# A change to a kernel

A Trainium2 kernel in Tile for eight cores. Each change is traced through the code before it is run; then its result is given, and at the end why.

## The inputs

From the reference program:

~~~python
kernel_name = 'mk_macaron_d1_jaxref_r4_16d556'
_drawn_inputs = setup_float32
def setup_float32(seed: int=0):
    np.random.seed(seed)
    _w = jnp.asarray
    def _L0_attn_setup():
        import jax, jax.numpy as jnp
        import numpy as np
        import math
        B, T, D, H = (2, 512, 256, 16)
        DH = D // H
        def rotate_half(x):
            x1 = x[..., ::2]
            x2 = x[..., 1::2]
            return jnp.stack((-x2, x1), axis=-1).reshape(x.shape)
        key = jax.random.key(0)
        k1, k2, k3 = jax.random.split(key, 3)
        x = jax.random.normal(k1, (B, T, D), dtype=jnp.float32)
        Wqkv = jax.random.normal(k2, (3 * D, D), dtype=jnp.float32) * (1.0 / math.sqrt(D))
        Wo = jax.random.normal(k3, (D, D), dtype=jnp.float32) * (1.0 / math.sqrt(D))
        return {'x': x, 'Wqkv': Wqkv, 'Wo': Wo}
    _L0_attn_in = _L0_attn_setup()
    def _L0_ffn_setup():
        import jax, jax.numpy as jnp
        import numpy as np
        TOP_K = 2
        key = jax.random.key(0)
        ks = jax.random.split(key, 6)
        B, S, D, E = (8, 1024, 256, 8)
        s = 1.0 / np.sqrt(D)
        return {'x': jax.random.normal(ks[0], (B, S, D), dtype=jnp.float32), 'Wr': jax.random.normal(ks[1], (D, E), dtype=jnp.float32) * s, 'br': jnp.zeros((E,), dtype=jnp.float32), 'W1': jax.random.normal(ks[2], (E, D, D), dtype=jnp.float32) * s, 'b1': jnp.zeros((E, D), dtype=jnp.float32), 'W2': jax.random.normal(ks[3], (E, D, D), dtype=jnp.float32) * s, 'b2': jnp.zeros((E, D), dtype=jnp.float32)}
    _L0_ffn_in = _L0_ffn_setup()
    _d = {'L0_attn_x': _L0_attn_in['x'], 'L0_attn_Wqkv': _L0_attn_in['Wqkv'], 'L0_attn_Wo': _L0_attn_in['Wo'], 'L0_ffn_Wr': _L0_ffn_in['Wr'], 'L0_ffn_br': _L0_ffn_in['br'], 'L0_ffn_W1': _L0_ffn_in['W1'], 'L0_ffn_b1': _L0_ffn_in['b1'], 'L0_ffn_W2': _L0_ffn_in['W2'], 'L0_ffn_b2': _L0_ffn_in['b2']}
    _x0 = _d['L0_attn_x']
    _d['L0_attn_x'] = jax.random.normal(jax.random.fold_in(jax.random.key(0), 1), (32, 512, 256), dtype=_x0.dtype)
    del _x0
    return _d
def setup_float32(seed=0):
    import zlib
    import numpy as np
    out = dict(_drawn_inputs(seed))
    spreads = {'L0_ffn_br': (0.0, 0.1), 'L0_ffn_b1': (0.0, 0.1), 'L0_ffn_b2': (0.0, 0.1)}
    factors = {}
    for name, (base, spread) in spreads.items():
        noise = np.random.default_rng([zlib.crc32(name.encode()), seed]).standard_normal(out[name].shape)
        drawn = base * np.exp(spread * noise) if base else spread * noise
        out[name] = jnp.asarray(drawn.astype(out[name].dtype))
    for name, factor in factors.items():
        out[name] = (out[name] * factor).astype(out[name].dtype)
    return out
def setup_inputs():
    return {k: jnp.asarray(v).astype(jnp.bfloat16) for k, v in setup_float32(0).items()}
~~~

## The kernel

This version passes the check below.

~~~python
import itertools
import math
import numpy as np
from concourse import bass, bass_isa, mybir
from concourse.libnrt import PhysicalAddress, get_dma_mask_from_physical, logical_to_physical_core_id
BF = mybir.dt.bfloat16
F32 = mybir.dt.float32
U32 = mybir.dt.uint32
ALU = mybir.AluOpType
ACTF = mybir.ActivationFunctionType
ENG = mybir.EngineType
NB = 4
EPS = 1e-5
SAFE = 1e30
def input_shard_spec():
    return {"L0_attn_x": (("core_a", "core_b", "hbm"), None, None)}
def kernel(tc, ins, outs):
    nc = tc.nc
    out = outs[0]
    x = ins["L0_attn_x"]
    Wqkv, Wo = ins["L0_attn_Wqkv"], ins["L0_attn_Wo"]
    Wr, br = ins["L0_ffn_Wr"], ins["L0_ffn_br"]
    W1, b1, W2, b2 = ins["L0_ffn_W1"], ins["L0_ffn_b1"], ins["L0_ffn_W2"], ins["L0_ffn_b2"]
    import ml_dtypes
    pos = np.arange(512, dtype=np.float64)
    freqs = np.exp(-math.log(10000.0) * np.arange(0, 16, 2) / 16.0)
    rowf = freqs[(np.arange(128) % 16) // 2]
    ang = rowf[:, None] * pos[None, :]
    sign = np.where(np.arange(128) % 2 == 0, -1.0, 1.0)[:, None]
    cs = np.concatenate([np.cos(ang), np.sin(ang) * sign], axis=1).astype(ml_dtypes.bfloat16)
    cs_d = nc.inline_tensor(cs, name="rope_cs")
    ident_d = nc.inline_tensor(np.eye(128).astype(ml_dtypes.bfloat16), name="ident_bf16")
    par = ((np.arange(128) % 32) // 16)[:, None]
    hm_d = nc.inline_tensor(np.concatenate([par == 0, par == 1], axis=1).astype(np.float32), name="head_mask")
    iota_d = nc.inline_tensor(np.tile(np.arange(8, dtype=np.float32), (4, 1)), name="iota8")
    from contextlib import ExitStack
    with ExitStack() as es:
        pool = lambda name, bufs, **kw: es.enter_context(tc.sbuf_pool(name=name, bufs=bufs, **kw))
        cst = pool("cst", 1)
        PIECES = [(0, 0, 4), (1, 0, 4), (2, 0, 4), (3, 0, 2), (3, 2, 2)]
        land = [
            nc.dram_tensor(f"land{i}", (7, n * 128, 256), BF, kind="Internal") for i, (_, _, n) in enumerate(PIECES)
        ]
        lands = [l[:, :, :] for l in land]
        cc = es.enter_context(tc.collective(replica_groups=[list(range(8))], shared_outs=lands, sems=len(PIECES)))
        work = pool("work", 2)
        small = pool("small", 4)
        epool = pool("ep", 16)
        ps = es.enter_context(tc.psum_pool(name="ps", bufs=1))
        def mm_ps(shape, dt, name):
            return ps.tile(shape, dt, name=name, tag="aux", bufs=2)
        x0r = cst.tile([4, 256], BF, name="x0r")
        nc.sync.dma_start(out=x0r[:], in_=x[:, 0, :])
        ident = cst.tile([128, 128], BF, name="ident")
        nc.scalar.dma_start(out=ident[:], in_=ident_d[:, :])
        wr_sb = cst.tile([128, 2, 8], BF, name="wr_sb")
        nc.scalar.dma_start(out=wr_sb[:], in_=Wr[:, :].rearrange("(k p) e -> p k e", p=128))
        br_sb = cst.tile([4, 8], BF, name="br_sb")
        nc.gpsimd.dma_start(out=br_sb[:], in_=br[None, :].to_broadcast([4, 8]))
        iota8 = cst.tile([4, 8], F32, name="iota8")
        nc.gpsimd.dma_start(out=iota8[:], in_=iota_d[:, :])
        xs = []
        for b in range(NB):
            t = cst.tile([128, 4, 256], BF, name=f"x{b}")
            nc.sync.dma_start(out=t[:], in_=x[b, :, :].rearrange("(t p) d -> p t d", p=128))
            xs.append(t)
        b1_sb = cst.tile([8, 256], BF, name="b1_sb")
        nc.gpsimd.dma_start(out=b1_sb[:], in_=b1[:, :])
        hm_sb = cst.tile([128, 2], F32, name="hm_sb")
        nc.gpsimd.dma_start(out=hm_sb[:], in_=hm_d[:, :])
        wqkv_r = cst.tile([128, 6, 256], BF, name="wqkv_r")
        nc.scalar.dma_start(out=wqkv_r[:], in_=Wqkv[:, :].rearrange("(m p) d -> p m d", p=128))
        wo_r = cst.tile([128, 2, 256], BF, name="wo_r")
        nc.scalar.dma_start(out=wo_r[:], in_=Wo[:, :].rearrange("(m p) d -> p m d", p=128))
        cs_sb = cst.tile([128, 2, 512], BF, name="cs_sb")
        nc.scalar.dma_start(out=cs_sb[:], in_=cs_d[:, :].rearrange("p (c t) -> p c t", c=2))
        euler = cst.tile([128, 1], F32, name="euler")
        nc.vector.memset(euler[:], math.e)
        ones1 = cst.tile([128, 1], F32, name="ones1")
        nc.vector.memset(ones1[:], 1.0)
        onesf = cst.tile([128, 128], F32, name="onesf")
        nc.vector.memset(onesf[:], 1.0 / 256.0)
        b2_sb = cst.tile([128, 256], BF, name="b2_sb")
        nc.vector.memset(b2_sb[:], 0.0)
        nc.gpsimd.dma_start(out=b2_sb[0:8, :], in_=b2[:, :])
        ohbs = []
        for i in range(2):
            t = cst.tile([128, 4, 128], BF, name=f"ohb{i}")
            nc.vector.memset(t[:], 0.0)
            ohbs.append(t)
        mhalf = cst.tile([128, 4], F32, name="mhalf")
        nc.vector.memset(mhalf[:], -0.5)
        warm = cst.tile([128, 4], F32, name="warm")
        nc.scalar.activation(out=warm[:], in_=mhalf[:], func=ACTF.Gelu)
        VS = []
        for i in range(NB):
            t = cst.tile([128, 4, 16, 17], BF, name=f"vs{i}")
            nc.vector.memset(t[:, :, :, 16:17], 1.0)
            VS.append(t)
        def rstd_of(var, n):
            ve = small.tile([128, n], F32, name="ve")
            nc.vector.tensor_scalar(out=ve[:], in0=var, scalar1=EPS, scalar2=None, op0=ALU.add)
            r = small.tile([128, n], F32, name="rs")
            nc.gpsimd.tensor_tensor(out=r[:], in0=ve[:], in1=mhalf[:, 0:n], op=ALU.pow)
            return r
        def split_hl(src, shape, name):
            hl = small.tile([128, 2] + shape, BF, name=name)
            nc.vector.tensor_copy(out=hl[:, 0], in_=src)
            nc.vector.tensor_tensor(out=hl[:, 1], in0=src, in1=hl[:, 0], op=ALU.subtract)
            return hl
        def ln_fm_pre(xf):
            cat = small.tile([128, 2, 8], F32, name="cat")
            nc.vector.tensor_copy(out=cat[:, :, 0:4], in_=xf[:])
            nc.vector.tensor_tensor(out=cat[:, :, 4:8], in0=xf[:], in1=xf[:], op=ALU.mult)
            return cat
        def ln_fm_a(xf, cat):
            p = mm_ps([128, 8], F32, "t0p")
            for k in range(2):
                nc.tensor.matmul(p[:], lhsT=onesf[:], rhs=cat[:, k, :], start=k == 0, stop=k == 1)
            mq = small.tile([128, 8], F32, name="mq")
            nc.vector.tensor_copy(out=mq[:], in_=p[:])
            var = small.tile([128, 4], F32, name="var")
            nc.vector.tensor_tensor(out=var[:], in0=mq[:, 0:4], in1=mq[:, 0:4], op=ALU.mult)
            nc.vector.tensor_tensor(out=var[:], in0=mq[:, 4:8], in1=var[:], op=ALU.subtract)
            nc.vector.tensor_scalar(out=var[:], in0=var[:], scalar1=0.0, scalar2=EPS, op0=ALU.max, op1=ALU.add)
            r = small.tile([128, 4], F32, name="rs")
            nc.gpsimd.tensor_tensor(out=r[:], in0=var[:], in1=mhalf[:, 0:4], op=ALU.pow)
            xn = small.tile([128, 2, 4], F32, name="xn0")
            nc.vector.tensor_tensor(
                out=xn[:], in0=xf[:], in1=mq[:, 0:4].unsqueeze(1).to_broadcast([128, 2, 4]), op=ALU.subtract
            )
            return xn, r
        def ln_fm_b(xn, r):
            nc.vector.tensor_tensor(
                out=xn[:], in0=xn[:], in1=r[:].unsqueeze(1).to_broadcast([128, 2, 4]), op=ALU.mult
            )
            return split_hl(xn[:], [2, 4], "xnhl")
        def route_logits(hl, tag):
            p = mm_ps([4, 8], F32, "lgp")
            i = 0
            for k in range(2):
                for q in range(2):
                    nc.tensor.matmul(p[:], lhsT=hl[:, q, k, :], rhs=wr_sb[:, k, :], start=i == 0, stop=i == 3)
                    i += 1
            lg = small.tile([4, 8], F32, name="lg")
            nc.vector.tensor_tensor(out=lg[:], in0=p[:], in1=br_sb[:], op=ALU.add)
            m8 = small.tile([4, 8], F32, name="m8")
            nc.vector.max(out=m8[:], in_=lg[:])
            idx = cst.tile([4, 8], U32, name=f"idx{tag}")
            nc.vector.max_index(out=idx[:], in_max=m8[:], in_values=lg[:])
            return idx
        def fetch(idx, b, w1t, w2t):
            for e in range(2):
                w1t[b, e] = wexp.tile([128, 2, 256], BF, name=f"w1_{b}{e}")
                w2t[b, e] = wexp.tile([128, 2, 256], BF, name=f"w2_{b}{e}")
            ei = [nc.sync.value_load(idx[b : b + 1, e : e + 1], min_val=0, max_val=7) for e in range(2)]
            for src, dst in ((W1, w1t), (W2, w2t)):
                for e in range(2):
                    nc.sync.dma_start(
                        out=dst[b, e][:],
                        in_=src[bass.ds(ei[e], 1), :, :].rearrange("o (k p) f -> p (o k) f", p=128),
                    )
        def onehot(idx):
            idf = small.tile([4, 8], F32, name="idf")
            nc.vector.tensor_copy(out=idf[:], in_=idx[:])
            oh = small.tile([4, 2, 8], BF, name="oh")
            for e in range(2):
                nc.vector.tensor_scalar(
                    out=oh[:, e, :], in0=iota8[:], scalar1=idf[:, e : e + 1], scalar2=None, op0=ALU.is_equal
                )
            return oh
        def onehot_T(oh):
            pt = mm_ps([8, 2, 4], BF, "ohp")
            for e in range(2):
                nc.tensor.transpose(pt[:, e, :], oh[:, e, :], ident[0:4, 0:4])
            ohT = small.tile([8, 2, 4], BF, name="ohT")
            nc.vector.tensor_copy(out=ohT[:], in_=pt[:])
            return ohT
        def bias_select(ohT, tag):
            pb = mm_ps([128, 2, 2, 4], F32, "b1p")
            for ec in range(2):
                nc.tensor.matmul(
                    pb[:, ec], lhsT=b1_sb[:, ec * 128 : ec * 128 + 128], rhs=ohT[:], start=True, stop=True
                )
            b1s = cst.tile([128, 2, 2, 4], F32, name=f"b1s{tag}")
            nc.vector.tensor_copy(out=b1s[:], in_=pb[:])
            ohs = small.tile([8, 4], F32, name="ohs")
            nc.vector.tensor_tensor(out=ohs[:], in0=ohT[:, 0, :], in1=ohT[:, 1, :], op=ALU.add)
            nc.vector.tensor_copy(out=ohbs[tag][0:8], in_=ohs[:].unsqueeze(2).to_broadcast([8, 4, 128]))
            return b1s, ohbs[tag]
        wexp = pool("wexp", 1)
        def ln_sums(src, ts):
            n = len(ts)
            st = small.tile([128, n, 6], F32, name="st")
            mv = small.tile([128, n, 2], F32, name="mv")
            for i, t in enumerate(ts):
                nc.vector.bn_stats(out=st[:, i, :], in_=src[:, t, :])
            for i in range(n):
                nc.vector.bn_aggr(out=mv[:, i, :], in_=st[:, i, :])
            return mv, rstd_of(mv[:, :, 1], n)
        def ln_scale(src, ts, mv, r, act=False, xn=None):
            n = len(ts)
            if xn is None:
                xn = work.tile([128, n, 256], BF, name="xn", bufs=3)
            if act:
                nb = small.tile([128, n], F32, name="nb")
                nc.vector.scalar_tensor_tensor(
                    out=nb[:], in0=mv[:, :, 0], scalar=-1.0, in1=r[:], op0=ALU.mult, op1=ALU.mult
                )
            for i, t in enumerate(ts):
                if act:
                    nc.scalar.activation(
                        out=xn[:, i, :], in_=src[:, t, :], func=ACTF.Identity, bias=nb[:, i : i + 1],
                        scale=r[:, i : i + 1],
                    )
                else:
                    nc.vector.tensor_scalar(
                        out=xn[:, i, :], in0=src[:, t, :], scalar1=mv[:, i, 0:1], scalar2=r[:, i : i + 1],
                        op0=ALU.subtract, op1=ALU.mult,
                    )
            return xn
        def ln_stats(src, ts, xn=None):
            return ln_scale(src, ts, *ln_sums(src, ts), xn=xn)
        evac = lambda: tc.high_priority(offset=400)
        def copy(act, out, in_):
            if act:
                nc.scalar.copy(out=out, in_=in_)
            else:
                nc.vector.tensor_copy(out=out, in_=in_)
        def to_T(xn, n, name, act=False, xT=None):
            p = mm_ps([128, 2, n * 128], BF, "tp")
            for t in range(n):
                for k in range(2):
                    nc.tensor.transpose(
                        p[:, k, t * 128 : t * 128 + 128], xn[:, t, k * 128 : k * 128 + 128], ident[:]
                    )
            if xT is None:
                xT = work.tile([128, 2, n * 128], BF, name=name)
            with evac():
                copy(act, xT[:], p[:])
            return xT
        def ffn_h(b, xT, n, r, hT, e):
            p = ps.tile([128, 2, 512], F32, name="sc", tag="sc", bufs=3)
            for ec in range(2):
                for k in range(2):
                    nc.tensor.matmul(
                        p[:, ec, 0 : n * 128], lhsT=r[0][b, e][:, k, ec * 128 : ec * 128 + 128], rhs=xT[:, k, :],
                        start=k == 0, stop=k == 1,
                    )
            for ec in range(2):
                nc.scalar.activation(
                    out=hT[:, e * 2 + ec, :], in_=p[:, ec, 0 : n * 128], func=ACTF.Gelu,
                    bias=r[2][:, ec, e, b : b + 1],
                )
        def ffn_o(b, hT, src, dst, ts, tp, r):
            p = mm_ps([128, 2, 256], F32, "fo")
            for tt in range(2):
                t = tp * 2 + tt
                nc.tensor.matmul(p[:, tt, :], lhsT=r[3][:, b, :], rhs=b2_sb[:], start=True, stop=False)
                for e in range(2):
                    for ec in range(2):
                        nc.tensor.matmul(
                            p[:, tt, :], lhsT=hT[:, e * 2 + ec, t * 128 : t * 128 + 128],
                            rhs=r[1][b, e][:, ec, :], start=False, stop=e == 1 and ec == 1,
                        )
            d0 = ts[0] + tp * 2
            with evac():
                nc.vector.scalar_tensor_tensor(
                    out=dst[:, d0 : d0 + 2, :], in0=p[:], scalar=0.25, in1=src[:, tp * 2 : tp * 2 + 2, :],
                    op0=ALU.mult, op1=ALU.add,
                )
        t0 = {}
        def token0_hidden():
            w1t, w2t, b1s = r1[0], r1[1], r1[2]
            p = mm_ps([128, 4, 2, 2], F32, "h0p")
            for b in range(NB):
                for e in range(2):
                    for ec in range(2):
                        i = 0
                        for k in range(2):
                            for q in range(2):
                                nc.tensor.matmul(
                                    p[:, b, e, ec : ec + 1], lhsT=w1t[b, e][:, k, ec * 128 : ec * 128 + 128],
                                    rhs=hl1[:, q, k, b : b + 1], start=i == 0, stop=i == 3,
                                )
                                i += 1
            h0 = small.tile([128, 4, 2, 2], F32, name="h0")
            nc.vector.tensor_tensor(out=h0[:], in0=p[:], in1=b1s[:].rearrange("p c e b -> p b e c"), op=ALU.add)
            g0 = small.tile([128, 16], F32, name="g0")
            nc.scalar.activation(out=g0[:], in_=h0[:].rearrange("p b e c -> p (b e c)"), func=ACTF.Gelu)
            t0["ghl"] = split_hl(g0[:], [16], "ghl")
        def proj_fm(w, off, hl, name):
            p = mm_ps([128, 2, 4], F32, name)
            for vt in range(2):
                i = 0
                for k in range(2):
                    for q in range(2):
                        nc.tensor.matmul(
                            p[:, vt, :], lhsT=w[:, k, off + vt * 128 : off + 128 + vt * 128], rhs=hl[:, q, k, :],
                            start=i == 0, stop=i == 3,
                        )
                        i += 1
            return p
        def token0_gen():
            p = mm_ps([128, 2, 4], F32, "o0p")
            w2t, ohb, ghl = r1[1], r1[3], t0["ghl"]
            o0 = small.tile([128, 2, 4], F32, name="o0")
            for fc in range(2):
                for b in range(NB):
                    o = p[:, fc, b : b + 1]
                    nc.tensor.matmul(
                        o, lhsT=b2_sb[:, fc * 128 : fc * 128 + 128], rhs=ohb[:, b, 0:1], start=True, stop=False
                    )
                    for e in range(2):
                        for ec in range(2):
                            for q in range(2):
                                c = b * 4 + e * 2 + ec
                                nc.tensor.matmul(
                                    o, lhsT=w2t[b, e][:, ec, fc * 128 : fc * 128 + 128], rhs=ghl[:, q, c : c + 1],
                                    start=False, stop=e == 1 and ec == 1 and q == 1,
                                )
                nc.vector.tensor_copy(out=o0[:, fc, :], in_=p[:, fc, :])
                if fc == 0:
                    yield
            x01 = small.tile([128, 2, 4], F32, name="x01")
            nc.vector.scalar_tensor_tensor(
                out=x01[:], in0=o0[:], scalar=0.25, in1=x0f[:], op0=ALU.mult, op1=ALU.add
            )
            cat = ln_fm_pre(x01)
            yield
            hl = ln_fm_b(*ln_fm_a(x01, cat))
            yield
            p = proj_fm(wT, 512, hl, "v0p")
            v0 = small.tile([128, 2, 4], F32, name="v0")
            nc.vector.tensor_copy(out=v0[:], in_=p[:])
            vhl = split_hl(v0[:], [2, 4], "vhl")
            yield
            p = proj_fm(woT, 0, vhl, "w0p")
            x02 = small.tile([128, 2, 4], F32, name="x02")
            nc.vector.tensor_tensor(out=x02[:], in0=p[:], in1=x01[:], op=ALU.add)
            cat = ln_fm_pre(x02)
            yield
            hl2 = ln_fm_b(*ln_fm_a(x02, cat))
            yield
            t0["idx"] = route_logits(hl2, 1)
            oh = onehot(t0["idx"])
            yield
            ohT = onehot_T(oh)
            yield
            t0["r2"] = ({}, {}) + bias_select(ohT, 1)
            yield
        def qkv_gen(b, state):
            xn = ln_stats(x1s[b], range(4))
            vs = VS[b]
            yield
            xT = to_T(xn, 4, "xTq", b == 0)
            yield
            for i in (1, 0):
                raw = work.tile([128, 2, 512], BF, name="raw")
                for m in range(2):
                    p = mm_ps([128, 512], F32, "qk")
                    for k in range(2):
                        c = i * 256 + m * 128
                        nc.tensor.matmul(
                            p[:], lhsT=wT[:, k, c : c + 128], rhs=xT[:, k, :], start=k == 0, stop=k == 1
                        )
                    with evac():
                        copy(b == 0, raw[:, m, :], p[:])
                    if m == 0:
                        yield
                swp = work.tile([128, 2, 512], BF, name="swp")
                nc.sync.dma_start(out=swp[0:128:2], in_=raw[1:128:2])
                nc.sync.dma_start(out=swp[1:128:2], in_=raw[0:128:2])
                t1 = work.tile([128, 2, 512], BF, name="t1", bufs=1)
                nc.vector.tensor_tensor(
                    out=t1[:], in0=raw[:], in1=cs_sb[:, 0:1, :].to_broadcast([128, 2, 512]), op=ALU.mult
                )
                t2 = work.tile([128, 2, 512], BF, name="t2", bufs=1)
                (nc.gpsimd if b and not i else nc.vector).tensor_tensor(
                    out=t2[:], in0=swp[:], in1=cs_sb[:, 1:2, :].to_broadcast([128, 2, 512]), op=ALU.mult
                )
                rot = work.tile([128, 2, 512], BF, name=("qT", "kT")[i], bufs=(4, 2)[i])
                nc.vector.tensor_tensor(out=rot[:], in0=t1[:], in1=t2[:], op=ALU.add)
                if i == 0:
                    state["q"] = rot
                else:
                    state["k"] = []
                    for par in range(2):
                        kp = work.tile([128, 2, 512], BF, name=f"k{par}", bufs=4)
                        nc.vector.tensor_scalar(
                            out=kp[:], in0=rot[:], scalar1=hm_sb[:, par : par + 1], scalar2=None, op0=ALU.mult
                        )
                        state["k"].append(kp)
                yield
            for tp in range(2):
                p = mm_ps([128, 2, 256], F32, "v")
                for tt in range(2):
                    t = tp * 2 + tt
                    for k in range(2):
                        nc.tensor.matmul(
                            p[:, tt, :], lhsT=xT[:, k, t * 128 : t * 128 + 128], rhs=wT[:, k, 512:768],
                            start=k == 0, stop=k == 1,
                        )
                with evac():
                    nc.vector.tensor_copy(
                        out=vs[:, tp * 2 : tp * 2 + 2, :, 0:16].rearrange("p t h d -> p (t h) d"),
                        in_=p[:].rearrange("p t (h d) -> p (t h) d", d=16),
                    )
                yield
        KINDS = {
            "a0": [(0, 0, 256)],
            "mx": [(1, 128, 128), (3, 384, 128)],
            "b0": [(0, 256, 256)],
            "b1": [(1, 256, 256)],
            "b2": [(2, 256, 256)],
        }
        def burst(state, loc, m, kind):
            qT, kk = state["q"], state["k"]
            pp = [ps.tile([128, 2, 512], F32, name="sc", tag="sc", bufs=3) for _ in range(2)]
            EE = [epool.tile([128, 2, 512], BF, name="E") for _ in range(2)]
            off = 0
            for j, q0, n in KINDS[kind]:
                for par in range(2):
                    for r in range(4):
                        rr = slice(32 * r, 32 * r + 32)
                        nc.tensor.matmul(
                            pp[r // 2][:, r % 2, off : off + n], lhsT=kk[par][rr, m, j * 128 : j * 128 + 128],
                            rhs=qT[rr, m, q0 : q0 + n], start=True, stop=True,
                        )
                        for i in range(q0 // 128, (q0 + n) // 128):
                            loc[m * 8 + r * 2 + par, j, i] = (EE[r // 2], r % 2, off + i * 128 - q0)
                    off += n
            for p, E in zip(pp, EE):
                nc.scalar.activation(out=E[:], in_=p[:], func=ACTF.Exp, scale=0.25)
                if kind in ("a0", "b2"):
                    v = E[:].rearrange("p k (e q) -> p (k e) q", e=2)[:, :, 0:128]
                elif kind == "mx":
                    v = E[:].rearrange("p k (e q) -> p (k e) q", q=128)
                else:
                    continue
                nc.gpsimd.affine_select(
                    out=v, in_=v, pattern=[[0, v.shape[1]], [1, 128]],
                    compare_op=ALU.is_ge, fill=0.0, base=0, channel_multiplier=-1,
                )
        def pv_part(b, loc, m, half, pv, js, first):
            vs = VS[b]
            for h in range(8):
                for i in range(2 * half, 2 * half + 2):
                    for j in range(i + 1):
                        if j not in js:
                            continue
                        E, bank, c = loc[m * 8 + h, j, i]
                        nc.tensor.matmul(
                            pv[:, i % 2, h, :], lhsT=E[:, bank, c : c + 128], rhs=vs[:, j, m * 8 + h, :],
                            start=first, stop=False, skip_group_check=True,
                        )
                        first = False
        def pv_norm(b, m, half, pv, o_sb):
            rc = small.tile([128, 2, 8], F32, name="rc")
            with evac():
                nc.vector.reciprocal(out=rc[:], in_=pv[:, :, :, 16])
                o_v = o_sb[:, 2 * half : 2 * half + 2, m * 128 : m * 128 + 128]
                nc.vector.tensor_tensor(
                    out=o_v.rearrange("p i (h d) -> p i h d", d=16),
                    in0=pv[:, :, :, 0:16], in1=rc[:].unsqueeze(3).to_broadcast([128, 2, 8, 16]), op=ALU.mult,
                )
                junk = small.tile([128, 2, 8], F32, name="junk")
                nc.vector.scalar_tensor_tensor(
                    out=junk[:], in0=rc[:], scalar=1.0, in1=pv[:, :, :, 16], op0=ALU.mult, op1=ALU.add,
                    accum_out=sums[:, b * 4 + half * 2 + m : b * 4 + half * 2 + m + 1],
                )
        CHECKED = [ENG.PE, ENG.DVE, ENG.Pool]
        def guard_flag(lo, hi):
            n = hi - lo
            p = mm_ps([1, n], F32, "gs")
            nc.tensor.matmul(p[:], lhsT=ones1[:], rhs=sums[:, lo:hi], start=True, stop=True)
            good = small.tile([1, n], F32, name="good")
            flag = small.tile([1, 1], U32, name="flag")
            with evac():
                nc.vector.tensor_scalar(out=good[:], in0=p[:], scalar1=SAFE, scalar2=None, op0=ALU.is_lt)
                nc.vector.tensor_reduce(out=flag[:], in_=good[:], axis=mybir.AxisListType.X, op=ALU.min)
            return flag
        def guard(label, part):
            ok = nc.values_load(flags[label][0:1, 0:1], engines=CHECKED, min_val=0, max_val=1)
            with tc.If(ok == 0, preferred_fallthrough_block=False):
                done = tails_done[part]
                exact_attention(part[0], done["o"], done["ts"])
                done["redo"]()
        def exact_attention(b, o_sb, ts):
            qT, kk, vs = states[b]["q"], states[b]["k"], VS[b]
            nt, nj = len(ts), ts[-1] + 1
            q0, n = ts[0] * 128, nt * 128
            ident32 = work.tile([128, 128], F32, name="g_id", bufs=1)
            nc.vector.tensor_copy(out=ident32[:], in_=ident[:])
            for h0 in range(0, 16, 4):
                oTu = work.tile([128, 512], F32, name="g_o", bufs=1)
                nc.vector.memset(oTu[:], 0.0)
                for h in range(h0, h0 + 4):
                    m, r, par = h // 8, (h % 8) // 2, h % 2
                    rr = slice(32 * r, 32 * r + 32)
                    s = work.tile([128, 4, 512], F32, name="g_s", bufs=1)
                    for j0 in range(0, nj, 2):
                        p = ps.tile([128, 2, 512], F32, name="sc", tag="sc", bufs=3)
                        for j in range(j0, j0 + 2):
                            nc.tensor.matmul(
                                p[:, j - j0, 0:n], lhsT=kk[par][rr, m, j * 128 : j * 128 + 128],
                                rhs=qT[rr, m, q0 : q0 + n], start=True, stop=True,
                            )
                        nc.vector.tensor_scalar(
                            out=s[:, j0 : j0 + 2, 0:n], in0=p[:, :, 0:n], scalar1=0.25, scalar2=None, op0=ALU.mult
                        )
                    sv = s[:, 0:nj, 0:n]
                    nc.gpsimd.affine_select(
                        out=sv, in_=sv, pattern=[[-128, nj], [1, n]], compare_op=ALU.is_ge, fill=-3e38, base=q0,
                        channel_multiplier=-1,
                    )
                    mk = work.tile([128, 512], F32, name="g_k", bufs=1)
                    nc.vector.tensor_reduce(
                        out=mk[:, 0:n], in_=sv.rearrange("p j q -> p q j"), axis=mybir.AxisListType.X, op=ALU.max
                    )
                    mx = work.tile([128, 512], F32, name="g_m", bufs=1)
                    nc.gpsimd.partition_all_reduce(mx[:, 0:n], mk[:, 0:n], 128, bass_isa.ReduceOp.max)
                    nc.vector.tensor_tensor(
                        out=sv, in0=sv, in1=mx[:, 0:n].unsqueeze(1).to_broadcast([128, nj, n]), op=ALU.subtract
                    )
                    nc.vector.tensor_scalar(out=sv, in0=sv, scalar1=-100.0, scalar2=None, op0=ALU.max)
                    E = work.tile([128, 4, 512], BF, name="g_e", bufs=1)
                    ev = E[:, 0:nj, 0:n]
                    nc.gpsimd.tensor_tensor(
                        out=ev, in0=euler[:].unsqueeze(2).to_broadcast([128, nj, n]), in1=sv, op=ALU.pow
                    )
                    g = slice(32 * (h - h0), 32 * (h - h0) + 17)
                    po = mm_ps([128, 512], F32, "gO")
                    for j in range(nj):
                        nc.tensor.matmul(
                            po[g, 0:n], lhsT=vs[:, j, h, :], rhs=E[:, j, 0:n], start=j == 0, stop=j == nj - 1
                        )
                    nc.vector.tensor_copy(out=oTu[g, 0:n], in_=po[g, 0:n])
                pt = mm_ps([128, 4, 128], F32, "gT")
                for i in range(nt):
                    nc.tensor.transpose(pt[:, i, :], oTu[:, i * 128 : i * 128 + 128], ident32[:])
                ptv = pt[:, 0:nt, :].rearrange("p i (g d) -> p i g d", d=32)
                rc = small.tile([128, 4, 4], F32, name="g_rc")
                nc.vector.reciprocal(out=rc[:, 0:nt], in_=ptv[:, :, :, 16])
                nc.vector.tensor_tensor(
                    out=o_sb[:, ts[0] : nj, h0 * 16 : h0 * 16 + 64].rearrange("p i (g d) -> p i g d", d=16),
                    in0=ptv[:, :, :, 0:16], in1=rc[:, 0:nt].unsqueeze(3).to_broadcast([128, nt, 4, 16]),
                    op=ALU.mult,
                )
        def pv_half(b, loc, m, half, o_sb):
            pv = mm_ps([128, 2, 8, 17], F32, "pv")
            pv_part(b, loc, m, half, pv, (3, 2, 1, 0), True)
            pv_norm(b, m, half, pv, o_sb)
        tails_done = {}
        def tail_gen(b, o_sb, ts, y, check=None):
            n = len(ts)
            x2 = work.tile([128, n, 256], BF, name="x2", bufs=4)
            made = {}
            def project(oT, tp):
                p = mm_ps([128, 2, 256], F32, "wo")
                for tt in range(2):
                    t = tp * 2 + tt
                    for k in range(2):
                        nc.tensor.matmul(
                            p[:, tt, :], lhsT=oT[:, k, t * 128 : t * 128 + 128], rhs=woT[:, k, :],
                            start=k == 0, stop=k == 1,
                        )
                d0 = ts[0] + tp * 2
                with evac():
                    nc.vector.tensor_tensor(
                        out=x2[:, tp * 2 : tp * 2 + 2, :], in0=p[:], in1=x1s[b][:, d0 : d0 + 2, :], op=ALU.add
                    )
            def redo():
                oT = to_T(o_sb[:, ts[0] : ts[-1] + 1, :], n, "oT")
                for tp in range(n // 2):
                    project(oT, tp)
                if "xn" in made:
                    ln_stats(x2, range(n), made["xn"])
                if "xT" in made:
                    to_T(made["xn"], n, "xT", xT=made["xT"])
            tails_done[b, ts[0]] = {"o": o_sb, "ts": ts, "redo": redo}
            oT = to_T(o_sb[:, ts[0] : ts[-1] + 1, :], n, "oT")
            yield
            for tp in range(n // 2):
                project(oT, tp)
                if tp < n // 2 - 1:
                    yield
            if check:
                guard(check, (b, ts[0]))
            xn = made["xn"] = ln_stats(x2, range(n))
            yield
            xT = made["xT"] = to_T(xn, n, "xT")
            yield
            r2 = t0["r2"]
            hT = work.tile([128, 4, n * 128], BF, name="hT", bufs=3)
            for e in range(2):
                ffn_h(b, xT, n, r2, hT, e)
                yield
            for tp in range(n // 2):
                ffn_o(b, hT, x2, y, ts, tp, r2)
                yield
        def links(arm):
            base = arm.logical - arm.logical % 8
            node = arm.node_id_4
            t0_ = logical_to_physical_core_id(base, node)
            masks = {
                q: get_dma_mask_from_physical(logical_to_physical_core_id(base + q, node), t0_) for q in range(1, 8)
            }
            return arm.logical % 8, PhysicalAddress.from_phys(t0_, node_id=node), masks
        def send(i):
            b, ta, n = PIECES[i]
            src = ys[b][:, ta : ta + n, :]
            for arm in tc.SwitchCoreId([ENG.Pool], n=128):
                r, tgt, masks = links(arm)
                if r:
                    cc.remote_dma(
                        land[i][r - 1, :, :].rearrange("(t p) d -> p t d", p=128), src, remote_sem=cc.sems[i],
                        pid=tgt.pnc, routing_id=tgt.rid, dma_engine_mask=masks[r],
                    )
        def collect(i, last=False):
            b, ta, n = PIECES[i]
            for arm in tc.SwitchCoreId([ENG.Pool, ENG.SP] + ([ENG.Activation] if last else []), n=128):
                r, tgt, masks = links(arm)
                if r == 0:
                    inc = sum(bin(v).count("1") for v in masks.values())
                    cc.wait_inc(cc.sems[i], inc, acquire=[lands[i]])
                    tok = slice(ta * 128, (ta + n) * 128)
                    nc.sync.dma_start(
                        out=out[b, tok, :].rearrange("(t p) d -> p t d", p=128), in_=ys[b][:, ta : ta + n, :]
                    )
                    for q in range(1, 8):
                        eng = nc.scalar if last and q % 2 else nc.sync
                        eng.dma_start(out=out[q * 4 + b, tok, :], in_=land[i][q - 1, :, :])
        x1s = [cst.tile([128, 4, 256], BF, name=f"x1_{b}") for b in range(NB)]
        ys = [cst.tile([128, 4, 256], BF, name=f"y{b}") for b in range(NB)]
        states = [{} for _ in range(NB)]
        wT = cst.tile([128, 2, 768], BF, name="wT")
        woT = cst.tile([128, 2, 256], BF, name="woT")
        sums = cst.tile([128, 16], F32, name="sums")
        xns = []
        order = tc.manual_schedule(engines={ENG.PE, ENG.Activation})
        order.__enter__()
        with tc.manual_schedule(engines={ENG.DVE}):
            p = mm_ps([128, 2, 4], BF, "x0p")
            for k in range(2):
                nc.tensor.transpose(p[:, k, :], x0r[:, k * 128 : k * 128 + 128], ident[0:4, 0:4])
            x0f = cst.tile([128, 2, 4], F32, name="x0f")
            nc.vector.tensor_copy(out=x0f[:], in_=p[:])
            lnf = ln_fm_a(x0f, ln_fm_pre(x0f))
            ls0 = ln_sums(xs[0], range(4))
            hl1 = ln_fm_b(*lnf)
            idx = route_logits(hl1, 0)
            w1t, w2t = {}, {}
            for b in range(NB):
                fetch(idx, b, w1t, w2t)
            oh = onehot(idx)
            ohT = onehot_T(oh)
            xns.append(ln_scale(xs[0], range(4), *ls0))
            b1s, ohb = bias_select(ohT, 0)
            r1 = (w1t, w2t, b1s, ohb)
            xT = to_T(xns[0], 4, "xT")
            wtp = ps.tile([128, 2, 1024], BF, name="sc", tag="sc", bufs=3)
            for k in range(2):
                for m in range(6):
                    nc.tensor.transpose(
                        wtp[:, k, m * 128 : m * 128 + 128], wqkv_r[:, m, k * 128 : k * 128 + 128], ident[:]
                    )
                for m in range(2):
                    nc.tensor.transpose(
                        wtp[:, k, 768 + m * 128 : 896 + m * 128], wo_r[:, m, k * 128 : k * 128 + 128], ident[:]
                    )
            lss = [None, ln_sums(xs[1], range(4))]
            lss.append(ln_sums(xs[2], range(4)))
            nc.scalar.copy(out=wT[:], in_=wtp[:, :, 0:768])
            nc.scalar.copy(out=woT[:], in_=wtp[:, :, 768:1024])
            xns.append(ln_scale(xs[1], range(4), *lss[1]))
        def step(g, n=1):
            for _ in range(n):
                if g is not None:
                    next(g, None)
        g_qkv = qkv_gen(0, states[0])
        hTs = {}
        def fo(b, tp):
            ffn_o(b, hTs[b], xs[b], x1s[b], range(4), tp, r1)
        for b in range(NB):
            hTs[b] = work.tile([128, 4, 512], BF, name="hT", bufs=3)
            ffn_h(b, xT, 4, r1, hTs[b], 0)
            if b:
                fo(b - 1, 0)
            if b == 3:
                step(g_qkv, 2)
            ffn_h(b, xT, 4, r1, hTs[b], 1)
            if b == 0:
                lss.append(ln_sums(xs[3], range(4)))
            if b < 3:
                xT = to_T(xns[b + 1], 4, "xT")
            if b:
                fo(b - 1, 1)
            if b < 2:
                xns.append(ln_scale(xs[b + 2], range(4), *lss[b + 2], True))
            if b == 1:
                step(g_qkv)
            if b == 2:
                step(g_qkv, 3)
        token0_hidden()
        cc.wait_entry_barrier(synchronizes=lands)
        ORDER = [
            (0, "a0"), (0, "mx"), (1, "a0"), (1, "mx"),
            (0, "b2"), (0, "b1"), (0, "b0"), (1, "b2"), (1, "b1"), (1, "b0"),
        ]
        FLAGS = {(1, 6): ("p", 0, 4), (2, 6): ("q", 4, 8), (3, 2): ("r", 8, 12), (3, 6): ("s", 12, 14)}
        GUARDS = {(1, 9): ("p", (0, 0)), (2, 9): ("q", (1, 0))}
        flags = {}
        FETCH = {(1, 1): 0, (1, 9): 1, (2, 9): 2, (3, 3): 3}
        FIRST = ["MK", "MK", "KQ", "AQ", "KQ", "BKQ", "QK", "F", "CKN", "FQK"]
        MID = ["MQ", "XQ", "TQ", "AQ", "TT", "BQ", "Q", "", "CN", ""]
        LAST = ["M1", "11X00", "OOT", "AOT", "OT", "B", "H", "HT", "TTC", "TTH"]
        pend = g_next = g_tok = None
        tails = {}
        g_next = g_qkv
        for b in range(NB):
            loc = {}
            last = b == NB - 1
            o_sb = work.tile([128, 4, 256], BF, name="o_sb", bufs=4)
            if b == 0:
                g_tok = token0_gen()
            g_mine = g_next
            if b == 0:
                g_next = qkv_gen(1, states[1])
                step(g_next)
            else:
                g_next = g_after
            g_after = None
            g_tail = tails[b - 1] = tail_gen(b - 1, pend[4], range(4), ys[b - 1], last and "r") if b else None
            g_old = itertools.chain(tails[1], tails[0]) if last else None
            g_half = tail_gen(b, o_sb, range(0, 2), ys[b], "s") if last else None
            for g, (m, kind) in enumerate(ORDER):
                burst(states[b], loc, m, kind)
                if g == 6 and b + 2 < NB:
                    g_after = qkv_gen(b + 2, states[b + 2])
                    step(g_after)
                if (b, g) in GUARDS:
                    guard(*GUARDS[b, g])
                for c in (FIRST if b == 0 else LAST if last else MID)[g] + {(1, 0): "K", (2, 7): "0"}.get((b, g), ""):
                    if c == "M":
                        step(g_mine)
                    elif c == "K":
                        with evac():
                            step(g_tok)
                    elif c == "O":
                        step(g_old)
                    elif c in "01":
                        step(tails[int(c)])
                    elif c == "T":
                        step(g_tail)
                    elif c == "H":
                        step(g_half)
                    elif c == "Q":
                        step(g_next)
                    elif c == "N":
                        step(g_after)
                    elif c == "F":
                        fo(3, 0 if g < 9 else 1)
                    elif c == "X":
                        pv_half(*pend)
                    else:
                        m_, half = {"A": (0, 0), "B": (1, 0), "C": (0, 1)}[c]
                        pv_half(b, loc, m_, half, o_sb)
                if (b, g) in FLAGS:
                    label, lo, hi = FLAGS[b, g]
                    flags[label] = guard_flag(lo, hi)
                if (b, g) in FETCH:
                    fetch(t0["idx"], FETCH[b, g], t0["r2"][0], t0["r2"][1])
                if last and g == 2:
                    send(1)
                if last and g == 4:
                    send(0)
                if last and g == 7:
                    collect(1)
                if last and g == 9:
                    collect(0)
                    send(2)
            pend = (b, loc, 1, 1, o_sb)
        pv = mm_ps([128, 2, 8, 17], F32, "pv")
        pv_part(3, loc, 1, 1, pv, (3, 2, 1), True)
        step(g_half, 1)
        pv_part(3, loc, 1, 1, pv, (0,), False)
        pv_norm(3, 1, 1, pv, o_sb)
        step(g_half, 1)
        g_b = tail_gen(3, o_sb, range(2, 4), ys[3], "t")
        flags["t"] = guard_flag(14, 16)
        step(g_b, 2)
        step(g_half)
        send(3)
        collect(2)
        step(g_b, 4)
        send(4)
        collect(3, True)
        collect(4, True)
        order.__exit__(None, None, None)
~~~

## The check

Each version is built for the chip and then run in the instruction-level simulator with its race detector on. The run must end, and the outputs must be finite and agree with the reference within bounds. A version can fail by a data race, a semaphore race, a deadlock, NaN or inf, wrong values, a read of memory that it has not written, or a refusal by the build. The simulator fills memory that was never written with NaN and refuses most reads of bytes that still belong to an earlier tile. Tile gives a tile its slot at its first write; tiles of one tag take their slots in the order in which the code first writes them, while other ready work may be reordered; a deadlock over slots is found when the kernel is built. The race detector takes semaphore waits and drains, with what follows from them, as order. Queue order serves between TensorE's matmuls and transposes, except in the row-tile case below; on another engine it does not order a compute instruction's write after an earlier compute instruction's read, whatever the distance. It also counts as data races, when nothing orders them, two engines on one PSUM bank and 32-partition quadrant, reads included; two matmuls from different row tiles of one tiling mode into one bank and quadrant; and two Pool instructions in which different Q7 cores both read or both write the same 16 partitions, the cores being counted from each operand's start partition. A wait on an engine's compute instruction covers its earlier compute instructions. Most reads of SBUF or PSUM bytes last written under another tensor's name are refused, padding included.

## Change 1, to the kernel above

~~~diff
--- before.py
+++ after.py
@@ -99,7 +99,7 @@
             VS.append(t)
         def rstd_of(var, n):
             ve = small.tile([128, n], F32, name="ve")
-            nc.vector.tensor_scalar(out=ve[:], in0=var, scalar1=EPS, scalar2=None, op0=ALU.add)
+            nc.vector.tensor_scalar(out=ve[:], in0=var, scalar1=0.0, scalar2=EPS, op0=ALU.max, op1=ALU.add)
             r = small.tile([128, n], F32, name="rs")
             nc.gpsimd.tensor_tensor(out=r[:], in0=ve[:], in1=mhalf[:, 0:n], op=ALU.pow)
             return r
@@ -252,7 +252,7 @@
                     out=hT[:, e * 2 + ec, :], in_=p[:, ec, 0 : n * 128], func=ACTF.Gelu,
                     bias=r[2][:, ec, e, b : b + 1],
                 )
-        def ffn_o(b, hT, src, dst, ts, tp, r):
+        def ffn_o(b, hT, src, dst, ts, tp, r, xsum=None):
             p = mm_ps([128, 2, 256], F32, "fo")
             for tt in range(2):
                 t = tp * 2 + tt
@@ -265,10 +265,38 @@
                         )
             d0 = ts[0] + tp * 2
             with evac():
+                if xsum is not None:
+                    for t in range(2):
+                        nc.vector.scalar_tensor_tensor(
+                            out=dst[:, d0 + t, :], in0=p[:, t, :], scalar=0.25, in1=src[:, tp * 2 + t, :],
+                            op0=ALU.mult, op1=ALU.add, accum_out=xsum[:, d0 + t : d0 + t + 1],
+                        )
+                    return
                 nc.vector.scalar_tensor_tensor(
                     out=dst[:, d0 : d0 + 2, :], in0=p[:], scalar=0.25, in1=src[:, tp * 2 : tp * 2 + 2, :],
                     op0=ALU.mult, op1=ALU.add,
                 )
+        xsums, xsqs = {}, {}
+        for b in (1, 2):
+            xsums[b] = cst.tile([128, 4], F32, name=f"xsum{b}")
+            xsqs[b] = cst.tile([128, 4], F32, name=f"xsq{b}")
+        def squares(b, tp):
+            for t in (2 * tp, 2 * tp + 1):
+                sq = work.tile([128, 256], BF, name="sq")
+                nc.scalar.activation(
+                    out=sq[:], in_=x1s[b][:, t, :], func=ACTF.Square, accum_out=xsqs[b][:, t : t + 1]
+                )
+        def sums_of(b):
+            mv = small.tile([128, 4, 2], F32, name="mv")
+            nc.vector.tensor_scalar(
+                out=mv[:, :, 0], in0=xsums[b][:], scalar1=1.0 / 256.0, scalar2=None, op0=ALU.mult
+            )
+            m2 = small.tile([128, 4], F32, name="m2")
+            nc.vector.tensor_tensor(out=m2[:], in0=mv[:, :, 0], in1=mv[:, :, 0], op=ALU.mult)
+            nc.vector.scalar_tensor_tensor(
+                out=mv[:, :, 1], in0=xsqs[b][:], scalar=1.0 / 256.0, in1=m2[:], op0=ALU.mult, op1=ALU.subtract
+            )
+            return mv, rstd_of(mv[:, :, 1], 4)
         t0 = {}
         def token0_hidden():
             w1t, w2t, b1s = r1[0], r1[1], r1[2]
@@ -350,7 +378,10 @@
             t0["r2"] = ({}, {}) + bias_select(ohT, 1)
             yield
         def qkv_gen(b, state):
-            xn = ln_stats(x1s[b], range(4))
+            if b in xsums:
+                xn = ln_scale(x1s[b], range(4), *sums_of(b), act=b == 1)
+            else:
+                xn = ln_stats(x1s[b], range(4))
             vs = VS[b]
             yield
             xT = to_T(xn, 4, "xTq", b == 0)
@@ -376,7 +407,7 @@
                     out=t1[:], in0=raw[:], in1=cs_sb[:, 0:1, :].to_broadcast([128, 2, 512]), op=ALU.mult
                 )
                 t2 = work.tile([128, 2, 512], BF, name="t2", bufs=1)
-                (nc.gpsimd if b and not i else nc.vector).tensor_tensor(
+                (nc.gpsimd if b else nc.vector).tensor_tensor(
                     out=t2[:], in0=swp[:], in1=cs_sb[:, 1:2, :].to_broadcast([128, 2, 512]), op=ALU.mult
                 )
                 rot = work.tile([128, 2, 512], BF, name=("qT", "kT")[i], bufs=(4, 2)[i])
@@ -386,7 +417,13 @@
                 else:
                     state["k"] = []
                     for par in range(2):
-                        kp = work.tile([128, 2, 512], BF, name=f"k{par}", bufs=4)
+                        if b:
+                            kp = KZ[b, par]
+                            half = lambda t: t[:].rearrange("(a two c) m t -> two a c m t", two=2, c=16)[par]
+                            nc.sync.dma_start(out=half(kp), in_=half(rot))
+                            state["k"].append(kp)
+                            continue
+                        kp = work.tile([128, 2, 512], BF, name=f"k{par}", bufs=1)
                         nc.vector.tensor_scalar(
                             out=kp[:], in0=rot[:], scalar1=hm_sb[:, par : par + 1], scalar2=None, op0=ALU.mult
                         )
@@ -678,10 +715,15 @@
             for _ in range(n):
                 if g is not None:
                     next(g, None)
-        g_qkv = qkv_gen(0, states[0])
+        KZ = {}
+        for b in range(1, NB):
+            for par in range(2):
+                KZ[b, par] = cst.tile([128, 2, 512], BF, name=f"kz{b}{par}")
+                nc.gpsimd.memset(KZ[b, par][:], 0.0)
+        g_qkv, g_qkv1 = qkv_gen(0, states[0]), qkv_gen(1, states[1])
         hTs = {}
         def fo(b, tp):
-            ffn_o(b, hTs[b], xs[b], x1s[b], range(4), tp, r1)
+            ffn_o(b, hTs[b], xs[b], x1s[b], range(4), tp, r1, xsums.get(b))
         for b in range(NB):
             hTs[b] = work.tile([128, 4, 512], BF, name="hT", bufs=3)
             ffn_h(b, xT, 4, r1, hTs[b], 0)
@@ -700,8 +742,12 @@
                 xns.append(ln_scale(xs[b + 2], range(4), *lss[b + 2], True))
             if b == 1:
                 step(g_qkv)
+            if b > 1:
+                squares(b - 1, 0)
+                squares(b - 1, 1)
             if b == 2:
                 step(g_qkv, 3)
+        step(g_qkv1)
         token0_hidden()
         cc.wait_entry_barrier(synchronizes=lands)
         ORDER = [
@@ -726,8 +772,7 @@
                 g_tok = token0_gen()
             g_mine = g_next
             if b == 0:
-                g_next = qkv_gen(1, states[1])
-                step(g_next)
+                g_next = g_qkv1
             else:
                 g_next = g_after
             g_after = None
~~~

### Trace

1. The hunks, in order.
   - `rstd_of`: the add of EPS becomes max with 0.0, then add.
   - `ffn_o`: with `xsum`, two DVE instructions per call replace one, each with a column of `accum_out`.
   - New `xsum1/2` and `xsq1/2` in `cst`, `squares` (ACT, tag `sq`) and `sums_of` (tags `mv`, `m2`).
   - `qkv_gen` entry: b = 1, 2 use `sums_of`; b = 1 scales on ACT.
   - `t2` goes to Pool for both i when b > 0.
   - Masked keys for b > 0: a DMA from `rot` into `KZ[b, par]`; tags `k0`, `k1` drop to one slot.
   - Six `KZ` tiles, zeroed on Pool; `g_qkv1` is created early; `fo` passes `xsums.get(b)`.
   - `squares(b - 1, ...)` in the FFN loop, and `step(g_qkv1)` before `token0_hidden`.
   - The old creation and first step of generator 1 are removed.

2. `rstd_of`. `op0=ALU.max, op1=ALU.add` with two immediates is the form `ln_fm_a` uses on `var`. A slightly negative difference from the new variance formula becomes EPS before the `pow`. No NaN arises here.

3. `ffn_o`. For b = 1, tp = 0, d0 = 0: columns 0 and 1 of `xsum1`; for tp = 1, d0 = 2: columns 2 and 3. Each instruction has one PSUM input, `p[:, t, :]`, and one SBUF input, so the rule of one PSUM tensor input holds. `dst[:, d0 + t, :]` covers the same columns as before. The accumulator is fp32, the type `pv_norm` uses for `sums`. All four columns are written before `sums_of(1)`, which comes after the loop.

4. `squares`. At b = 2 the trip has issued `fo(1, 0)` and `fo(1, 1)` before `squares(1, 0)` and `squares(1, 1)`; at b = 3 the same holds for `fo(2, ...)`. So `x1s[1]` and `x1s[2]` are written first, and Tile adds the DVE-to-ACT wait. Could ACT's manual order form a cycle? At b = 3 the ACT order is Gelu(3,0), the copies of `qkv_gen(0)`, Gelu(3,1), squares; PE has ffn_h(3,0), fo(2,0), qkv, ffn_h(3,1), fo(2,1). Each ACT item needs only PE items that depend on earlier ACT items. It closes.

5. `sums_of`. Mean = `xsums/256`, `m2` = mean squared, and `xsq/256 - m2` is the variance. Operand order is `(in0 * scalar) - in1`, the right sign. `mv` has four slots: ls0, lss1, lss2, lss3, qkv0, then this one as the sixth, which needs lss1's slot; that one is freed by `ln_scale(xs[1], ...)` before the loop. It closes.

6. Early step. `xn` has three slots; the tiles are xns0 to xns3, qkv0's, then qkv1's. The sixth needs xns2's slot, released by `to_T(xns[b + 1], ...)` at b = 1. The number of `next` calls on generator 1 is unchanged: one before the bursts, then the Q letters of b = 0 and the M of b = 1. No deadlock.

7. Space, within about 5 KiB of the limit, in bytes per partition with 32-byte padding.
   - `cst`: 48416 before, plus 128 for the sums and 6 × 2048 = 12288, gives 60832.
   - `work`: xn 6144, xT and xTq 8192, hT 12288, raw and swp 8192, t1 and t2 4096, qT 8192, kT 4096, k0 and k1 4096, o_sb 8192, x2 8192, oT 4096, g_ tiles 18944, sq 1024: 95744.
   - `ep` 32768; `wexp` 16 × 1024 = 16384; `small` 1248 × 4 = 4992.
   - Total 210720. The Trainium skill's SBUF page leaves about 208 KiB after the descriptor scratch. It fits with about 2,100 to spare; the growth is 1280.

8. `t2` on Pool. Operands are SBUF, all starting at partition 0, so core k touches the same 16 partitions in `t2`, in the `KZ` memsets and in `affine_select`. No two cores share partitions. `t2` keeps one slot and its DVE reader.

9. `KZ` lifetimes. Each of the six tiles serves one b, so no slot is reused. The memset names the whole tile before the DMA writes it, and Tile orders the two. For b = 0, `k0` and `k1` are made once each, so one slot is enough.

10. The key DMA: `half = lambda t: t[:].rearrange("(a two c) m t -> two a c m t", two=2, c=16)[par]`, then `nc.sync.dma_start(out=half(kp), in_=half(rot))`. With 128 partitions a = 4. After `[par]` the pattern is a: step 32 rows, count 4; c: step 1 row, count 16; then m and t, 1024 contiguous elements. If flat indexing held, par = 0 would select partitions 0-15, 32-47, 64-79 and 96-111, exactly what `hm_sb` keeps. The intended arithmetic is right.

11. Does a DMA reach those partitions? Steps 32 and 1 with counts 4 and 16 cannot merge into one partition dimension, since 16 × 1 is not 32. So c is a non-leading dimension that steps whole partitions, on both source and destination. The Trainium skill's page on DMA states that such a pattern builds and runs, but the partition comes from dim 0 only and later steps are applied inside that partition's row. Its exemption is for a destination walked through a shape register, which the printed call does not use. The passing `swp[0:128:2]` copies use a single strided dim 0, so they do not raise the question.

12. The consequence by hand, b = 1, par = 0, i = 1. Dim 0 names partitions 0, 32, 64 and 96. For c = 0 the read is `rot`'s own row, 2048 bytes. For c = 1 it starts 2048 bytes further on in the same partition, past `rot`, and c = 15 ends 32768 bytes after `rot`'s start. `rot` is one 2048-byte slot of tag `kT`, so 15 of the 16 blocks are bytes of other tiles. The check refuses a read of bytes last written under another name. Writes through `half(kp)` would likewise leave `KZ[1, 0]` after the first block.

13. Would wrong values show first? Partitions 1-15 of `KZ[1, 0]` would stay zero and scores would be wrong, but the read past `rot` precedes any comparison of outputs. The page says the pattern builds, which speaks against a refusal by the build.

14. Weighing. Steps 2 to 9 close. The one open fault is the DMA of step 10, met on every schedule for b = 1. The forecast is a refused read outside the tile. The uncertainty is that a flat interpretation of the pattern would make the copy exact and leave nothing else against the change.

Verdict before the run: it reads memory that it has not written, or goes out of bounds (chance of passing: 42 in 100).

### Result

The version read memory that it had not written, or went out of bounds.

~~~text
concourse.bass_interp.WorkerFailure: Worker process crashed during simulation: 1 (exit code 1), 2 (exit code 1), 3 (exit code 1), 4 (exit code 1), 5 (exit code 1), 6 (exit code 1), 7 (exit code 1), 8 (exit code 1)
Worker 1 raised ValueError: kT_1090: access pattern [[32768, 4], [1, 16384]] at element offset 0, with 2-byte elements, spans bytes [0, 32768) of each partition, counted from the tensor's first byte there, but the tensor's bytes there are [0, 2048). On trn2 a run past the end does not wrap into the next partition: it lands on whatever is allocated after the tensor in the same one. Keep the access inside the tensor, or allocate one tensor that covers the whole range
(The other workers' errors are in this exception's `raised`, and on stderr.)
~~~

## Trying a fix

Steps 10 to 12 found it: `half(rot)` gives `kT_1090` the pattern [[32768, 4], [1, 16384]]: 32 rows of 1024 elements, four times, then 16 rows run together, 32768 bytes against 2048. A repair must put partitions in dim 0 alone; four contiguous 16-partition DMAs per parity do.

~~~diff
--- before.py
+++ after.py
@@ -420,6 +420,7 @@
                         if b:
                             kp = KZ[b, par]
-                            half = lambda t: t[:].rearrange("(a two c) m t -> two a c m t", two=2, c=16)[par]
-                            nc.sync.dma_start(out=half(kp), in_=half(rot))
+                            for a in range(4):
+                                p0 = 32 * a + 16 * par
+                                nc.sync.dma_start(out=kp[p0 : p0 + 16], in_=rot[p0 : p0 + 16])
                             state["k"].append(kp)
                             continue
~~~

Each DMA now covers 16 consecutive partitions and 2048 bytes in each, on both sides. The four blocks per parity are the partitions that `hm_sb` kept, and the memset supplies the zeros elsewhere. No tile is added. The new count is 24 key DMAs in place of six, all ordered by Tile after the memset and `rot`. What the first fault may have hidden is a wrong value from the two `accum_out` sums or a wait among the early steps; both look sound. Chance of passing: 77 in 100.

The patched version passed the check.

The run confirms the cure in the simulator: the sixteen-partition copies stay inside `rot` and `kp`, and the outputs agree. It does not test the two `accum_out` sums, the early step or the Pool `t2` one by one, and the patched version was not run on a chip. The DMA-made keys and the `KZ` tiles are kept; 24 key DMAs replace six. No other printed DMA uses such a two-level partition split of an SBUF tile.

## Why change 1 failed

The deciding rule is that only dim 0 of an SBUF access pattern selects partitions; a later step of whole rows runs on inside one partition. The message gives its second half, and the Trainium skill's page on DMA gives the rule for DMAs. Before the change, `tensor_scalar` with `hm_sb` masked all 128 partitions through dim 0.

A chip would be harmed too: that page gives trn2 measurements in which such a pattern builds, runs and mis-addresses, so the source would bring in neighbouring bytes and the destination would overwrite what follows `kp`. This kernel's case on a chip is not run.

The trace in hindsight. The forecast was right, and steps 10 to 12 decided it. Step 12 names another check, "refuses a read of bytes last written under another name"; the run was stopped by the pattern's span against the tensor's own bytes, whoever wrote the neighbours. The doubt in step 14, that a flat reading "would make the copy exact", is settled by the message. The space sum of step 7 recounts to 210720 bytes. The patched version keeps everything in steps 2 to 9, the `KZ` tiles and both Pool `t2` products included, so those doubts are closed in the simulator for the whole, though not for each hunk alone.

To carry over. When a DMA or a compute instruction takes a rearranged view of an SBUF tile, write out the [step, count] pairs and check that only dim 0 steps partitions. A later dimension that steps whole rows runs on inside one partition; the exemption is a DMA destination walked through a shape register, which step 11 names.
